# Weight-folding butterfly divided between GpSimd and VectorE in half-stages, with its completion marks and the lane prices of the scheduler revised

A Trainium2 kernel in raw Bass, reviewed for correctness before it was run.

## The reference

~~~python
import numpy as np
import jax
import jax.numpy as jnp
def _softmax(x, axis=-1):
    return jax.nn.softmax(x, axis=axis)
def _gelu(x):
    return jax.nn.gelu(x, approximate=True)
def _silu(x):
    return jax.nn.silu(x)
def _sigmoid(x):
    return jax.nn.sigmoid(x)
def _layernorm(x, axis=-1, eps=1e-05):
    m = jnp.mean(x, axis=axis, keepdims=True)
    v = jnp.var(x, axis=axis, keepdims=True)
    return (x - m) / jnp.sqrt(v + eps)
def _scatter_add(tgt, idx, src, axis=0):
    return tgt.at[idx].add(src)
def _segment_sum(src, seg, n):
    return jax.ops.segment_sum(src, seg, n)
kernel_name = 'mk_prb_d2_jaxref_r4_85ad11'
def setup_inputs(seed: int=0):
    np.random.seed(seed)
    _w = jnp.asarray
    def _L0_attn_setup():
        import jax, jax.numpy as jnp
        import numpy as np
        import math
        B, N, D, H = (1, 1024, 256, 16)
        HS = D // H
        NEG_INF = -10000.0
        key = jax.random.key(seed)
        k1, k2, k3, k4, k5 = jax.random.split(key, 5)
        return {'encodings': jax.random.normal(k1, (B, N, D), dtype=jnp.float32), 'attn_W': jax.random.normal(k2, (D, 3 * D), dtype=jnp.float32) * 0.02, 'attn_b': jax.random.normal(k3, (3 * D,), dtype=jnp.float32) * 0.02, 'out_W': jax.random.normal(k4, (D, D), dtype=jnp.float32) * 0.02, 'out_b': jax.random.normal(k5, (D,), dtype=jnp.float32) * 0.02}
    _L0_attn_in = _L0_attn_setup()
    def _L0_ffn_setup():
        import jax, jax.numpy as jnp
        import numpy as np
        B, S, H, E = (4, 512, 256, 8)
        key = jax.random.key(seed)
        k1, k2, k3 = jax.random.split(key, 3)
        scale_w = 1.0 / np.sqrt(H)
        return {'x': jax.random.normal(k1, (B, S, H), dtype=jnp.float32), 'router_w': jax.random.normal(k2, (H, E), dtype=jnp.float32) * scale_w, 'router_b': jnp.zeros((E,), dtype=jnp.float32), 'expert_w': jax.random.normal(k3, (E, H, H), dtype=jnp.float32) * scale_w, 'expert_b': jnp.zeros((E, H), dtype=jnp.float32)}
    _L0_ffn_in = _L0_ffn_setup()
    def _L1_attn_setup():
        import jax, jax.numpy as jnp
        import numpy as np
        EPS = 1e-06
        N_HEADS = 16
        def _project_static(x):
            sp = jnp.clip(x[..., 1:], -8.0, 8.0)
            x0 = jnp.sqrt(1.0 + jnp.sum(sp * sp, axis=-1, keepdims=True) + EPS)
            return jnp.concatenate([x0, sp], axis=-1)
        def _inner_static(x, y):
            return -x[..., 0] * y[..., 0] + jnp.sum(x[..., 1:] * y[..., 1:], axis=-1)
        def _log_map_approx(x, y):
            y = _project_static(y)
            xy = _inner_static(x, y)
            xy = jnp.minimum(xy, -(1.0 + EPS))[..., None]
            d = jnp.maximum(jnp.arccosh(jnp.maximum(-xy, 1.0 + EPS)), 0.001)
            dirv = y + xy * x
            dn = jnp.sqrt(jnp.maximum(_inner_static(dirv, dirv), EPS))[..., None]
            return d * dirv / (dn + EPS)
        def _dynamic_metric(x, mu, W1, b1, W2, b2):
            d = x.shape[-1]
            eta = jnp.ones((d,), x.dtype).at[0].set(-1.0)
            v = x - mu
            h = jnp.tanh(jnp.tanh(v @ W1.T + b1) @ W2.T + b2) * 0.1
            g = eta + h
            return jnp.concatenate([-jnp.abs(g[..., :1]), jnp.abs(g[..., 1:])], axis=-1)
        key = jax.random.key(seed)
        ks = jax.random.split(key, 9)
        B, T, d = (2, 512, 256)
        s = 0.02
        return {'x': jax.random.normal(ks[0], (B, T, d), jnp.float32), 'W1': jax.random.normal(ks[1], (2 * d, d), jnp.float32) * s, 'b1': jax.random.normal(ks[2], (2 * d,), jnp.float32) * s, 'W2': jax.random.normal(ks[3], (d, 2 * d), jnp.float32) * s, 'b2': jax.random.normal(ks[4], (d,), jnp.float32) * s, 'Wq': jax.random.normal(ks[5], (d, d), jnp.float32) * s, 'Wk': jax.random.normal(ks[6], (d, d), jnp.float32) * s, 'Wv': jax.random.normal(ks[7], (d, d), jnp.float32) * s, 'Wo': jax.random.normal(ks[8], (d, d), jnp.float32) * s}
    _L1_attn_in = _L1_attn_setup()
    def _L1_ffn_setup():
        import jax, jax.numpy as jnp
        import numpy as np
        D_MODEL = 256
        EXPANSION = 4
        D_HIDDEN = D_MODEL * EXPANSION
        NUM_STAGES = int(np.log2(D_HIDDEN))
        def butterfly(y, weights, dim):
            lead = y.shape[:-1]
            for stage in range(weights.shape[0]):
                s = 2 ** stage
                nb = dim // (2 * s)
                yr = y.reshape(*lead, nb, 2, s)
                a = yr[..., 0, :]
                b = yr[..., 1, :]
                w = weights[stage].reshape(nb, s, 2, 2)
                na = w[..., 0, 0] * a + w[..., 0, 1] * b
                nb2 = w[..., 1, 0] * a + w[..., 1, 1] * b
                y = jnp.stack([na, nb2], axis=-2).reshape(*lead, dim)
            return y
        key = jax.random.key(seed)
        ks = jax.random.split(key, 6)
        B, S = (4, 512)
        x = jax.random.normal(ks[0], (B, S, D_MODEL), jnp.float32)
        W_exp = jax.random.normal(ks[1], (D_MODEL, D_HIDDEN), jnp.float32) * 0.02
        b_exp = jnp.zeros((D_HIDDEN,), jnp.float32)
        up_weights = jax.random.normal(ks[2], (NUM_STAGES, D_HIDDEN // 2, 2, 2), jnp.float32) * 0.02
        up_bias = jnp.zeros((D_HIDDEN,), jnp.float32)
        down_weights = jax.random.normal(ks[3], (NUM_STAGES, D_HIDDEN // 2, 2, 2), jnp.float32) * 0.02
        W_con = jax.random.normal(ks[4], (D_HIDDEN, D_MODEL), jnp.float32) * 0.02
        b_con = jnp.zeros((D_MODEL,), jnp.float32)
        down_bias = jnp.zeros((D_MODEL,), jnp.float32)
        return dict(x=x, W_exp=W_exp, b_exp=b_exp, up_weights=up_weights, up_bias=up_bias, down_weights=down_weights, W_con=W_con, b_con=b_con, down_bias=down_bias)
    _L1_ffn_in = _L1_ffn_setup()
    _d = {'L0_attn_encodings': _L0_attn_in['encodings'], 'L0_attn_attn_W': _L0_attn_in['attn_W'], 'L0_attn_attn_b': _L0_attn_in['attn_b'], 'L0_attn_out_W': _L0_attn_in['out_W'], 'L0_attn_out_b': _L0_attn_in['out_b'], 'L0_ffn_router_w': _L0_ffn_in['router_w'], 'L0_ffn_router_b': _L0_ffn_in['router_b'], 'L0_ffn_expert_w': _L0_ffn_in['expert_w'], 'L0_ffn_expert_b': _L0_ffn_in['expert_b'], 'L1_attn_W1': _L1_attn_in['W1'], 'L1_attn_b1': _L1_attn_in['b1'], 'L1_attn_W2': _L1_attn_in['W2'], 'L1_attn_b2': _L1_attn_in['b2'], 'L1_attn_Wq': _L1_attn_in['Wq'], 'L1_attn_Wk': _L1_attn_in['Wk'], 'L1_attn_Wv': _L1_attn_in['Wv'], 'L1_attn_Wo': _L1_attn_in['Wo'], 'L1_ffn_W_exp': _L1_ffn_in['W_exp'], 'L1_ffn_b_exp': _L1_ffn_in['b_exp'], 'L1_ffn_up_weights': _L1_ffn_in['up_weights'], 'L1_ffn_up_bias': _L1_ffn_in['up_bias'], 'L1_ffn_down_weights': _L1_ffn_in['down_weights'], 'L1_ffn_W_con': _L1_ffn_in['W_con'], 'L1_ffn_b_con': _L1_ffn_in['b_con'], 'L1_ffn_down_bias': _L1_ffn_in['down_bias']}
    _x0 = _d['L0_attn_encodings']
    _d['L0_attn_encodings'] = jax.random.normal(jax.random.fold_in(jax.random.key(seed), 1), (8, 1024, 256), dtype=_x0.dtype)
    del _x0
    return _d
def reference(L0_attn_encodings, L0_attn_attn_W, L0_attn_attn_b, L0_attn_out_W, L0_attn_out_b, L0_ffn_router_w, L0_ffn_router_b, L0_ffn_expert_w, L0_ffn_expert_b, L1_attn_W1, L1_attn_b1, L1_attn_W2, L1_attn_b2, L1_attn_Wq, L1_attn_Wk, L1_attn_Wv, L1_attn_Wo, L1_ffn_W_exp, L1_ffn_b_exp, L1_ffn_up_weights, L1_ffn_up_bias, L1_ffn_down_weights, L1_ffn_W_con, L1_ffn_b_con, L1_ffn_down_bias):
    def _L0_attn_ref(encodings, attn_W, attn_b, out_W, out_b):
        import jax, jax.numpy as jnp
        import numpy as np
        import math
        B, N, D, H = (1, 1024, 256, 16)
        HS = D // H
        NEG_INF = -10000.0
        b, n, d = encodings.shape
        qkv = encodings @ attn_W + attn_b
        qkv = qkv.reshape(b, n, H, 3 * HS).transpose(0, 2, 1, 3)
        q, k, v = jnp.split(qkv, 3, axis=-1)
        scores = jnp.einsum('bhki,bhqi->bhkq', k, q) / math.sqrt(HS)
        mask = jnp.arange(n)[:, None] <= jnp.arange(n)[None, :]
        scores = jnp.where(mask, scores, jnp.float32(NEG_INF))
        prob = jax.nn.softmax(scores, axis=2)
        combined = jnp.einsum('bhkq,bhkl->bhql', prob, v)
        out = combined.transpose(0, 2, 1, 3).reshape(b, n, d)
        return out @ out_W + out_b
    def _L0_ffn_ref(x, router_w, router_b, expert_w, expert_b):
        import jax, jax.numpy as jnp
        import numpy as np
        B, S, H, E = (4, 512, 256, 8)
        b, s, h = x.shape
        xt = x.reshape(b * s, h)
        logits = xt @ router_w + router_b
        probs = jax.nn.softmax(logits, axis=-1)
        gate = jnp.max(probs, axis=-1)
        idx = jnp.argmax(probs, axis=-1)
        out_all = jnp.einsum('th,ehd->ted', xt, expert_w) + expert_b[None, :, :]
        e_out = jnp.take_along_axis(out_all, idx[:, None, None], axis=1)[:, 0, :]
        y = gate[:, None] * e_out
        return y.reshape(b, s, h)
    def _L1_attn_ref(x, W1, b1, W2, b2, Wq, Wk, Wv, Wo):
        import jax, jax.numpy as jnp
        import numpy as np
        EPS = 1e-06
        N_HEADS = 16
        def _project_static(x):
            sp = jnp.clip(x[..., 1:], -8.0, 8.0)
            x0 = jnp.sqrt(1.0 + jnp.sum(sp * sp, axis=-1, keepdims=True) + EPS)
            return jnp.concatenate([x0, sp], axis=-1)
        def _inner_static(x, y):
            return -x[..., 0] * y[..., 0] + jnp.sum(x[..., 1:] * y[..., 1:], axis=-1)
        def _log_map_approx(x, y):
            y = _project_static(y)
            xy = _inner_static(x, y)
            xy = jnp.minimum(xy, -(1.0 + EPS))[..., None]
            d = jnp.maximum(jnp.arccosh(jnp.maximum(-xy, 1.0 + EPS)), 0.001)
            dirv = y + xy * x
            dn = jnp.sqrt(jnp.maximum(_inner_static(dirv, dirv), EPS))[..., None]
            return d * dirv / (dn + EPS)
        def _dynamic_metric(x, mu, W1, b1, W2, b2):
            d = x.shape[-1]
            eta = jnp.ones((d,), x.dtype).at[0].set(-1.0)
            v = x - mu
            h = jnp.tanh(jnp.tanh(v @ W1.T + b1) @ W2.T + b2) * 0.1
            g = eta + h
            return jnp.concatenate([-jnp.abs(g[..., :1]), jnp.abs(g[..., 1:])], axis=-1)
        B, T, d = x.shape
        h, dh = (N_HEADS, d // N_HEADS)
        mu = jnp.zeros((d,), x.dtype).at[0].set(1.0)
        mu = jnp.broadcast_to(mu, (B, T, d))
        v = _log_map_approx(mu, x)
        q = (v @ Wq.T).reshape(B, T, h, dh).transpose(0, 2, 1, 3)
        k = (v @ Wk.T).reshape(B, T, h, dh).transpose(0, 2, 1, 3)
        vv = (v @ Wv.T).reshape(B, T, h, dh).transpose(0, 2, 1, 3)
        g_x = _dynamic_metric(x, mu, W1, b1, W2, b2)
        gh = g_x.reshape(B, T, h, dh).transpose(0, 2, 1, 3)
        sc = jnp.einsum('bhqd,bhkd->bhqk', q * gh, k) / jnp.sqrt(jnp.asarray(dh, x.dtype))
        at = jax.nn.softmax(sc, axis=-1)
        out = jnp.einsum('bhqk,bhkd->bhqd', at, vv).transpose(0, 2, 1, 3).reshape(B, T, d)
        out = out @ Wo.T
        return _project_static(_project_static(mu) + out * 0.1)
    def _L1_ffn_ref(x, W_exp, b_exp, up_weights, up_bias, down_weights, W_con, b_con, down_bias):
        import jax, jax.numpy as jnp
        import numpy as np
        D_MODEL = 256
        EXPANSION = 4
        D_HIDDEN = D_MODEL * EXPANSION
        NUM_STAGES = int(np.log2(D_HIDDEN))
        def butterfly(y, weights, dim):
            lead = y.shape[:-1]
            for stage in range(weights.shape[0]):
                s = 2 ** stage
                nb = dim // (2 * s)
                yr = y.reshape(*lead, nb, 2, s)
                a = yr[..., 0, :]
                b = yr[..., 1, :]
                w = weights[stage].reshape(nb, s, 2, 2)
                na = w[..., 0, 0] * a + w[..., 0, 1] * b
                nb2 = w[..., 1, 0] * a + w[..., 1, 1] * b
                y = jnp.stack([na, nb2], axis=-2).reshape(*lead, dim)
            return y
        h = jnp.einsum('bsd,dh->bsh', x, W_exp) + b_exp
        h = butterfly(h, up_weights, D_HIDDEN)
        h = jax.nn.gelu(h + up_bias, approximate=False)
        h = butterfly(h, down_weights, D_HIDDEN)
        y = jnp.einsum('bsh,hd->bsd', h, W_con) + b_con
        return y + down_bias
    x = L0_attn_encodings
    xn = _layernorm(x, axis=-1)
    x = x + _L0_attn_ref(xn, L0_attn_attn_W, L0_attn_attn_b, L0_attn_out_W, L0_attn_out_b) + _L0_ffn_ref(xn, L0_ffn_router_w, L0_ffn_router_b, L0_ffn_expert_w, L0_ffn_expert_b)
    xn = _layernorm(x, axis=-1)
    x = x + _L1_attn_ref(xn, L1_attn_W1, L1_attn_b1, L1_attn_W2, L1_attn_b2, L1_attn_Wq, L1_attn_Wk, L1_attn_Wv, L1_attn_Wo) + _L1_ffn_ref(xn, L1_ffn_W_exp, L1_ffn_b_exp, L1_ffn_up_weights, L1_ffn_up_bias, L1_ffn_down_weights, L1_ffn_W_con, L1_ffn_b_con, L1_ffn_down_bias)
    return x
_drawn_inputs = setup_inputs
def setup_inputs(seed=0):
    import zlib
    import numpy as np
    out = dict(_drawn_inputs(seed))
    spreads = {'L0_ffn_router_b': (0.0, 0.1),
     'L0_ffn_expert_b': (0.0, 0.548),
     'L1_ffn_b_exp': (0.0, 0.1),
     'L1_ffn_up_bias': (0.0, 0.1),
     'L1_ffn_b_con': (0.0, 0.652),
     'L1_ffn_down_bias': (0.0, 0.667)}
    factors = {'L0_attn_attn_W': 6.815,
     'L0_attn_attn_b': 8.0,
     'L0_attn_out_W': 5.501,
     'L0_attn_out_b': 3.161,
     'L1_attn_W1': 64.0,
     'L1_attn_b1': 64.0,
     'L1_attn_W2': 64.0,
     'L1_attn_b2': 64.0,
     'L1_attn_Wq': 64.0,
     'L1_attn_Wk': 64.0,
     'L1_attn_Wv': 56.909,
     'L1_attn_Wo': 56.172}
    for name, (base, spread) in spreads.items():
        noise = np.random.default_rng([zlib.crc32(name.encode()), seed]).standard_normal(out[name].shape)
        drawn = base * np.exp(spread * noise) if base else spread * noise
        out[name] = jnp.asarray(drawn.astype(out[name].dtype))
    for name, factor in factors.items():
        out[name] = (out[name] * factor).astype(out[name].dtype)
    return out
~~~

## The kernel before

This version passed the check below.

Parts that the change does not touch are left out, as marked.

~~~python
from contextlib import ExitStack
import numpy as np
import concourse.bass as bass
from concourse import mybir
F32 = mybir.dt.float32
BF16 = mybir.dt.bfloat16
ALU = mybir.AluOpType
ACT = mybir.ActivationFunctionType
AX = mybir.AxisListType.X
P = 128
NB, T, D = 8, 1024, 256
H, HS = 16, 16
QH = 4
NQ = H // QH
TT = T // P
KC = D // P
NE = 8
FH = 1024
HT = FH // P
MH = 2 * D
MT = MH // P
STAGES = 10
HALF = 512
BLK = HS
Q_ORDER = (0, 0, 1, 0, 2, 1)
K_ORDER = (0, 1, 0, 2, 0, 1)
SROWS = BLK * len(Q_ORDER)
MROWS = 3
SCALE = HS ** -0.5
NEG = -1.0e30
BIG = 3.0e38
VC = HS + 1
LN_EPS = 1e-5
EPS = 1e-6
FIRST_AHEAD = 1.3
BUTTER_RATE = 0.25
class Counter:
    def __init__(self, sem):
        self.sem, self.n = sem, 0
    def add(self, by):
        self.n += by
        return self, self.n
class Lane:
    cost = 0.0
    def __init__(self, name, counter, price):
        self.name, self.counter, self.queue, self.known, self.price = name, counter, [], {}, price
    def wait(self, *marks):
        for m in marks:
            if m is None:
                continue
            counter, value = m
            if self.known.get(id(counter), 0) < value:
                self.known[id(counter)] = value
                self.queue.append(lambda eng, s=counter.sem, v=value: eng.wait_ge(s, v))
    def do(self, fn, *marks, done=None, by=1, signal=True, price=None):
        self.wait(*marks)
        Lane.cost += self.price if price is None else price
        if not signal:
            self.queue.append(lambda eng: fn(eng))
            return None
        counter = done or self.counter
        mark = counter.add(by)
        self.queue.append(lambda eng, s=counter.sem: fn(eng).then_inc(s, by))
        return mark
    def run(self, eng):
        for step in self.queue:
            step(eng)
class Memory:
    def __init__(self, nc, ctx):
        self.nc, self.ctx, self.held = nc, ctx, {}
    def get(self, name, make):
        if name not in self.held:
            self.held[name] = make()
        return self.held[name]
def two_layers(mem, a, out, plan):
    nc, ctx = mem.nc, mem.ctx
    def sb(name, shape, dt=F32):
        return mem.get(name, lambda: ctx.enter_context(nc.sbuf_tensor(name, shape, dt)))
    def bank(name):
        return mem.get(name, lambda: ctx.enter_context(nc.psum_tensor(name, [P, HALF], F32)))
    def sem(name):
        return Counter(mem.get(name, lambda: ctx.enter_context(nc.semaphore(name))))
    pe = Lane("pe", sem("pe_done"), 60)
    act = Lane("act", sem("act_done"), 100)
    dve = Lane("dve", sem("dve_done"), 100)
    pool = Lane("pool", sem("pool_done"), 100)
    sp = Lane("sp", None, 20)
    pe_scores, pe_max = sem("pe_scores"), sem("pe_max")
    act_exp, dve_max = sem("act_exp"), sem("dve_max")
    weights_in = sem("weights_in")
    def load(dst, src, counter, *marks):
        return sp.do(lambda e: e.dma_start(dst, src), *marks, done=counter, by=16)
    max_bank = [bank("max0"), bank("max1")]
    score_bank = [bank("score0"), bank("score1")]
    pv_bank = bank("pv")
    chain_bank = bank("chain")
    bulk_banks = [bank("bulk0"), bank("bulk1")]
    max_free, score_free = [None, None], [None, None]
    free = {"chain": None, 0: None, 1: None, "pv": None}
    ident, ident_bf = sb("ident", [P, P]), sb("ident_bf", [P, P], BF16)
    causal = sb("causal", [P, P], BF16)
    ones_row = sb("ones_row", [1, P])
    power = sb("power", [P, 2, TT])
    w0qk, b0qk = sb("w0qk", [P, KC, NQ, P]), sb("b0qk", [P, NQ])
    w0v, b0v = sb("w0v", [P, KC, D]), sb("b0v", [P, D])
    w0o, b0o = sb("w0o", [P, KC, D]), sb("b0o", [1, D])
    rw, rb = sb("rw", [P, KC, NE]), sb("rb", [P, NE])
    expert_b = sb("expert_b", [NE, D])
    first_wins = sb("first_wins", [P, TT, NE])
    w1qk, w1v, w1o = sb("w1qk", [P, KC, NQ, P]), sb("w1v", [P, KC, D]), sb("w1o", [P, KC, D])
    wm1, bm1, wm1c = sb("wm1", [P, KC, MH]), sb("bm1", [P, MT]), sb("wm1c", [P, MT])
    wm2, bm2, eta = sb("wm2", [P, MT, 2, P]), sb("bm2", [P, 2]), sb("eta", [P, 2])
    wexp, bexp = sb("wexp", [P, KC, FH]), sb("bexp", [P, HT])
    upb = sb("upb", [P, HT])
    wcon = sb("wcon", [P, HT, D])
# ... lines 116 to 119 left out
    values = [sb(f"values{i}", [P, TT, H, VC]) for i in range(2)]
    prob = [sb(f"prob{i}", [P, QH, HALF]) for i in range(2)]
    srcT = [sb(f"srcT{i}", [P, KC, T]) for i in range(2)]
    normT = sb("normT", [P, KC, T])
    acc = [sb(f"acc{i}", [P, TT, D]) for i in range(2)]
    tok = [sb(f"tok{i}", [P, TT, D]) for i in range(2)]
    part = [sb(f"part{i}", [P, T], BF16) for i in range(3)]
    rest, gated = sb("rest", [P, HALF]), sb("gated", [P, HALF])
    hid = sb("hid", [P, 4 * HALF])
    metric = sb("metric", [P, 2, T])
    turned, headsT = sb("turned", [P, HALF]), sb("headsT", [P, HALF])
    maxes = [sb(f"maxes{i}", [P, 2, QH, TT]) for i in range(2)]
    negmax = sb("negmax", [P, QH * TT])
# ... lines 133 to 136 left out
    rstd = sb("rstd", [P, TT])
    recip = sb("recip", [P, 4, QH])
    logit = sb("logit", [P, TT, NE])
    lwork = sb("lwork", [P, TT, NE])
    lmax, lsum = sb("lmax", [P, TT]), sb("lsum", [P, TT])
    gate_w = [sb(f"gate_w{i}", [P, TT, NE]) for i in range(2)]
    gateT = sb("gateT", [NE, HALF])
    x1_dram = mem.get("x1", lambda: nc.dram_tensor("x1_scratch", [NB, P, TT, D], F32, kind="Internal").ap())
    bf_w = metric[:, :, :].rearrange("p a b -> p (a b)").rearrange("p (c j) -> p c j", c=4)
    bf_t = hid[:, :].rearrange("p (c j) -> p c j", c=4)
    bias_row, dbias = normT[0:1, 0, :], normT[0:1, 1, 0:D]
    def bcast(ap, n, p=P):
        return ap.rearrange("(o n) -> o n", o=1).to_broadcast((p, n))
    W = {}
    def weight(name, dst, src):
        W[name] = load(dst, src, weights_in)
    x_in = [sem("x_in0"), sem("x_in1")]
    acc_out = [sem("acc_out0"), sem("acc_out1")]
    x_dram = a["x"].rearrange("b (t p) d -> b p t d", p=P, t=TT)
    out_dram = out.rearrange("b (t p) d -> b p t d", p=P, t=TT)
# ... lines 157 to 166 left out
    weight("eb", expert_b[:], a["expert_b"])
    weight("wexp", wexp[:], a["wexp"])
    weight("bexp", bias_row, a["b_exp"])
    weight("upb", upb[:], a["upb"])
    weight("bcon", bcon[:], a["b_con"])
# ... lines 172 to 175 left out
    weight("m1", wm1[:], a["wm1"])
    weight("bm1", bm1[:], a["bm1"])
    weight("m1c", wm1c[:], a["wm1c"])
    weight("m2", wm2[:], a["wm2"])
    weight("bm2", bm2[:], a["bm2"])
    all_weights = (weights_in, weights_in.n)
    zeroed = pool.do(lambda e: e.memset(ident[:], 0.0))
    id_ready = pool.do(lambda e: e.affine_select(out=ident[:], in_=ident[:], compare_op=ALU.not_equal,
                                                 fill=1.0, base=0, pattern=[[-1, P]],
                                                 channel_multiplier=1), zeroed)
    zeroed = pool.do(lambda e: e.memset(ident_bf[:], 0.0))
    idb_ready = pool.do(lambda e: e.affine_select(out=ident_bf[:], in_=ident_bf[:], compare_op=ALU.not_equal,
                                                  fill=1.0, base=0, pattern=[[-1, P]],
                                                  channel_multiplier=1), zeroed)
    zeroed = pool.do(lambda e: e.memset(causal[:], 0.0))
    causal_ready = pool.do(lambda e: e.affine_select(out=causal[:], in_=causal[:], compare_op=ALU.is_ge,
                                                     fill=NEG, base=0, pattern=[[-1, P]],
                                                     channel_multiplier=1), zeroed)
    consts = []
    one = pool.do(lambda e: e.memset(ones_row[:], 1.0), causal_ready)
    pool.wait(one)
    consts.append(pool.do(lambda e: e.memset(power[:, 0, :], -0.5)))
    consts.append(pool.do(lambda e: e.memset(power[:, 1, :], 0.5)))
    for n in range(NE):
        consts.append(pool.do(lambda e, n=n: e.memset(first_wins[:, :, n:n + 1], float(NE - n))))
    consts.append(dve.do(lambda e: e.memset(eta[:], 1.0)))
    dve.do(lambda e: e.memset(eta[0:1, 0:1], -1.0), consts[-1])
    for i in range(2):
        consts.append(pool.do(lambda e, i=i: e.memset(values[i][:, :, :, HS:VC], 1.0)))
    for i in range(3):
        k_ones = dve.do(lambda e, i=i: e.memset(kstack[i][SROWS:SROWS + MROWS, :, :], 1.0))
    ready = consts[-1]
    free["pv"] = dve.do(lambda e: e.memset(pv_bank[:], 0.0))
    blocks = [(0, 0), (0, 1)]
    for b in range(NB - 2):
        blocks += [(1, b), (0, b + 2)]
    blocks += [(1, NB - 2), (1, NB - 1)]
    NBL = len(blocks)
    NP_ = NBL * NQ
    srcT_ready, values_ready, normT_ready, metric_ready = {}, {}, {}, {}
    srcT_read, values_read = [None, None], [None, None]
    normT_read = metric_read = hid_read = None
    tok_read, acc_ready = [None, None], {}
    stack_in, stackm_in = [sem(f"stack_in{i}") for i in range(3)], [sem(f"stackm_in{i}") for i in range(3)]
    stack_ready, stackm_ready, stack_read = {}, {}, [None, None, None]
    maxes_read = [None, None]
    state = {"parts_read": None, "rest_read": None, "gated_read": None, "turned_read": None,
             "mpart": None, "hid_read": None, "normT_read": None, "metric_read": [None, None],
             "x1": {}, "ffn": None, "experts": [None, None], "gateT_read": None,
             "gate_read": [None, None], "recip": None, "metric_hold": None}
    expert_in = [sem("expert_in0"), sem("expert_in1")]
    heads_out = {}
    def mm(bk, lhsT, rhs, start, stop, *marks, done=False, counter=None):
        n = 1
        for size in rhs.shape[1:]:
            n *= size
        return pe.do(lambda e: e.matmul(bk, lhsT, rhs, start=start, stop=stop), *marks,
                     signal=done, done=counter, price=n * (4 if rhs.dtype == F32 else 1) / 2.4)
    def small_op(lane, fn, *marks):
        return lane.do(fn, *marks)
    def transpose_block(src, src_ready, dst, dst_free):
        last = None
        for t in range(0, TT, 2):
            for i in range(4):
                tile, c = t + i // 2, i % 2
                marks = (free["chain"], src_ready, id_ready, ready) if i == 0 else ()
                m = pe.do(lambda e, i=i, tile=tile, c=c: e.transpose(
                    chain_bank[:, i * P:(i + 1) * P], src[:, tile, c * P:(c + 1) * P], ident[:]),
                    *marks, signal=(i == 3))
            yield True
            view = dst[:, :, t * P:(t + 2) * P].rearrange("p c (t n) -> p t c n", t=2)
            last = act.do(lambda e, view=view: e.copy(view, chain_bank[:].rearrange(
                "p (t c n) -> p t c n", t=2, c=2)), m, *dst_free)
            free["chain"] = last
            yield False
        return last
    def norm_job(bi):
# ... lines 253 to 262 left out
        m2 = dve.do(lambda e: e.tensor_scalar(rstd[:], mv[:, :, 1:2].rearrange("p t o -> p (t o)"),
                                              LN_EPS, None, ALU.add), m2)
        r = pool.do(lambda e: e.tensor_tensor(rstd[:], rstd[:], power[:, 0, :], ALU.pow), m2, ready)
        yield False
        for t in range(TT):
            xn = dve.do(lambda e, t=t: e.tensor_scalar(y[:, t, :], x[:, t, :], mv[:, t, 0:1],
                                                       rstd[:, t:t + 1], ALU.subtract, ALU.mult),
                        r, m2, tok_read[buf])
            if t % 2 == 1:
                yield False
        if layer == 0:
            srcT_ready[bi] = yield from transpose_block(y, xn, srcT[buf], (srcT_read[buf],))
            tok_read[buf] = (pe.counter, pe.counter.n)
            return
        normT_ready[bi] = yield from transpose_block(y, xn, normT, (state["normT_read"],))
        turned_all = (pe.counter, pe.counter.n)
        S = lambda i: small[:, i, :]
        for t in range(TT):
            cl = dve.do(lambda e, t=t: e.tensor_scalar(y[:, t, :], y[:, t, :], 8.0, -8.0, ALU.min, ALU.max),
                        turned_all, xn)
            if t % 2 == 1:
                yield False
        for t in range(TT):
            m = dve.do(lambda e, t=t: e.scalar_tensor_tensor(
                out=gated[:, 0:D - 1], in0=y[:, t, 1:D], scalar=1.0, in1=y[:, t, 1:D], op0=ALU.mult,
                op1=ALU.mult, accum_out=small[:, 0, t:t + 1]), cl, state["gated_read"])
            state["gated_read"] = m
            if t % 2 == 1:
                yield False
        m = dve.do(lambda e: e.tensor_scalar(S(1), S(0), 1.0, EPS, ALU.add, ALU.add), m)
        m = pool.do(lambda e: e.tensor_tensor(S(2), S(1), power[:, 1, :], ALU.pow), m)
        yield False
        m = dve.do(lambda e: e.tensor_scalar(S(3), S(2), 1.0 + EPS, None, ALU.max), m)
        m = dve.do(lambda e: e.tensor_scalar(S(4), S(3), 1.0, None, ALU.subtract), m)
        m = dve.do(lambda e: e.scalar_tensor_tensor(out=S(5), in0=S(3), scalar=1.0, in1=S(4),
                                                    op0=ALU.add, op1=ALU.mult), m)
        m = pool.do(lambda e: e.tensor_tensor(S(6), S(5), power[:, 1, :], ALU.pow), m)
        m5 = dve.do(lambda e: e.tensor_tensor(S(7), S(2), S(3), ALU.subtract), m)
        yield False
        m = dve.do(lambda e: e.tensor_tensor(S(6), S(6), S(3), ALU.add), m)
        ln = act.do(lambda e: e.activation(S(8), S(6), ACT.Ln), m)
        m = dve.do(lambda e: e.tensor_tensor(S(9), S(7), S(7), ALU.mult), m5)
        m = dve.do(lambda e: e.tensor_tensor(S(9), S(0), S(9), ALU.subtract), m)
        m = dve.do(lambda e: e.tensor_scalar(S(9), S(9), EPS, None, ALU.max), m)
        m = pool.do(lambda e: e.tensor_tensor(S(10), S(9), power[:, 1, :], ALU.pow), m)
        yield False
        m = dve.do(lambda e: e.tensor_scalar(S(10), S(10), EPS, None, ALU.add), m)
        m = dve.do(lambda e: e.reciprocal(S(10), S(10)), m)
        m = dve.do(lambda e: e.scalar_tensor_tensor(out=S(11), in0=S(8), scalar=1e-3, in1=S(10),
# ... lines 312 to 345 left out
    def router_job(bi):
        buf = bi % 2
        G = gate_w[buf]
# ... lines 349 to 374 left out
    def next_bulk():
        state["bulk"] = i = 1 - state.get("bulk", 1)
        return i, bulk_banks[i]
    def experts_job(bi, quarter):
        buf = bi % 2
        for ex in range(2 * quarter, 2 * quarter + 2):
            s = ex % 2
            win = load(w_expert[s][:], a["expert_w"][ex], expert_in[s], state["experts"][s])
            for t in range(0, TT, 2):
                bk_i, bulk = next_bulk()
                for i in range(2):
                    for c in range(KC):
                        m = mm(bulk[:, i * D:(i + 1) * D], srcT[buf][:, c, (t + i) * P:(t + i + 1) * P],
                               w_expert[s][:, c, :], c == 0, c == KC - 1, free[bk_i], win,
                               srcT_ready[bi], done=(i == 1 and c == KC - 1))
                        yield True
                state["experts"][s] = m
                for i in range(2):
                    key = ("moe", bi, t + i)
                    last = dve.do(lambda e, i=i, t=t, ex=ex, bulk=bulk: e.scalar_tensor_tensor(
                        out=acc[buf][:, t + i, :], in0=bulk[:, i * D:(i + 1) * D],
                        scalar=gate_w[buf][:, t + i, ex:ex + 1], in1=acc[buf][:, t + i, :],
                        op0=ALU.mult, op1=ALU.add), m, state["gate_ready", bi], state.get(key))
                    state[key] = last
                free[bk_i] = last
# ... lines 400 to 402 left out
    def quad_job(n):
        bi, quad = divmod(n, NQ)
        layer, _ = blocks[bi]
        buf, slot = bi % 2, n % 3
        w = w0qk if layer == 0 else w1qk
        q0 = 0 if quad % 2 == 0 else 64
        k0 = 64 - q0
        for half in range(2):
            cols = slice(half * HALF, (half + 1) * HALF)
            for c in range(KC):
                m = mm(chain_bank[:], w[:, c, quad, :], srcT[buf][:, c, cols], c == 0, c == KC - 1,
                       free["chain"], srcT_ready[bi], all_weights, done=(c == KC - 1))
                yield True
            if layer == 0:
                bias = b0qk[:, quad:quad + 1]
                hi = act.do(lambda e, cols=cols, bias=bias: e.activation(
                    part[0][:, cols], chain_bank[:], ACT.Identity, bias=bias), m, state["parts_read"], all_weights)
                r = dve.do(lambda e, cols=cols, bias=bias: e.scalar_tensor_tensor(
                    out=rest[:], in0=chain_bank[:], scalar=bias, in1=part[0][:, cols],
                    op0=ALU.add, op1=ALU.subtract), hi, state["rest_read"])
                free["chain"] = r
            else:
                g = metric[q0:q0 + 64, quad // 2, cols]
                a1 = dve.do(lambda e, g=g: e.tensor_tensor(gated[q0:q0 + 64, :], chain_bank[q0:q0 + 64, :], g,
                                                           ALU.mult), m, metric_ready[bi, quad // 2], state["gated_read"])
                a2 = act.do(lambda e: e.copy(gated[k0:k0 + 64, :], chain_bank[k0:k0 + 64, :]), m, state["gated_read"])
                state["metric_read"][quad // 2] = a1
                pe.wait(a1)
                free["chain"] = a2
                hi = dve.do(lambda e, cols=cols: e.tensor_copy(part[0][:, cols], gated[:]), a1, a2, state["parts_read"])
                r = pool.do(lambda e, cols=cols: e.tensor_tensor(rest[:], gated[:], part[0][:, cols], ALU.subtract),
                            hi, state["rest_read"])
                state["gated_read"] = r
            mid = pool.do(lambda e, cols=cols: e.tensor_scalar(part[1][:, cols], rest[:], 1.0, 0.0, ALU.mult, ALU.add),
                          r, state["parts_read"])
            lo = pool.do(lambda e, cols=cols: e.tensor_tensor(part[2][:, cols], rest[:], part[1][:, cols], ALU.subtract),
                         mid, state["parts_read"])
            state["rest_read"] = lo
            yield False
        srcT_read[buf] = m
        for i, (pq, pk) in enumerate(zip(Q_ORDER, K_ORDER)):
            rows = slice(i * BLK, (i + 1) * BLK)
            load(qstack[slot][rows, :, :], part[pq][q0:q0 + 64, :], stack_in[slot], hi, lo, stack_read[slot])
            mark = load(kstack[slot][rows, :, :], part[pk][k0:k0 + 64, :], stack_in[slot])
        stack_ready[n] = mark
        state["parts_read"] = mark
        yield False
    def metric_job(bi):
        hidden = hid[:].rearrange("p (m n) -> p m n", m=MT)
        for half in range(2):
            cols = slice(half * HALF, (half + 1) * HALF)
            for mt in range(MT):
                bk_i, bulk = next_bulk()
                for c in range(KC):
                    m = mm(bulk[:], wm1[:, c, mt * P:(mt + 1) * P], normT[:, c, cols], c == 0, c == KC - 1,
                           free[bk_i], normT_ready[bi], all_weights, done=(c == KC - 1))
                    yield True
                th = act.do(lambda e, mt=mt, bulk=bulk: e.activation(hidden[:, mt, :], bulk[:], ACT.Tanh,
                                                          bias=bm1[:, mt:mt + 1]), m, state["hid_read"], state["bm1_ready"])
                free[bk_i] = th
                yield False
            for pair in range(2):
                bk_i, bulk = next_bulk()
                for kt in range(MT):
                    m = mm(bulk[:], wm2[:, kt, pair, :], hidden[:, kt, :], kt == 0, kt == MT - 1,
                           free[bk_i], th, done=(kt == MT - 1))
                    yield True
                g = metric[:, pair, cols]
                t2 = act.do(lambda e, g=g, pair=pair, bulk=bulk: e.activation(g, bulk[:], ACT.Tanh, bias=bm2[:, pair:pair + 1]),
                            m, state["metric_read"][pair], state["metric_hold"])
                free[bk_i] = t2
                metric_ready[bi, pair] = dve.do(lambda e, g=g, pair=pair: e.tensor_scalar(
                    g, g, 0.1, eta[:, pair:pair + 1], ALU.mult, ALU.add), t2, ready)
                yield False
            state["hid_read"] = m
        state["normT_read"] = m
    def ffn_job(bi, quarters):
        buf = bi % 2
        Q = T // 4
        hidden = hid[:].rearrange("p (h n) -> p h n", h=HT)
        for q in quarters:
            cols = slice(q * Q, (q + 1) * Q)
            for ht in range(0, HT, 2):
                bk_i, bulk = next_bulk()
                for i in range(2):
                    for c in range(KC):
                        m = mm(bulk[:, i * Q:(i + 1) * Q], wexp[:, c, (ht + i) * P:(ht + i + 1) * P],
                               normT[:, c, cols], c == 0, c == KC - 1, free[bk_i], normT_ready[bi],
                               state["ffn_ready"], state["ffn_ready2"], done=(i == 1 and c == KC - 1))
                        yield True
                ev = dve.do(lambda e, ht=ht, bulk=bulk: e.tensor_tensor(
                    hidden[:, ht:ht + 2, :], bulk[:].rearrange("p (h n) -> p h n", h=2),
                    bexp[:, ht:ht + 2].rearrange("p (h o) -> p h o", o=1).to_broadcast((P, 2, Q)), ALU.add),
                    m, state["hid_read"], state["ffn_bias"])
                free[bk_i] = ev
                yield False
            state["normT_read"] = m
            ge = act.do(lambda e: e.activation(hid[:], hid[:], ACT.Gelu), ev)
            yield False
            bk_i, bulk = next_bulk()
            for i in range(2):
                for ht in range(HT):
                    m = mm(bulk[:, i * D:(i + 1) * D], hidden[:, ht, i * P:(i + 1) * P], wcon[:, ht, :],
                           ht == 0, False, free[bk_i], ge)
                    yield True
                m = mm(bulk[:, i * D:(i + 1) * D], ones_row[:], bcon[:], False, True, state["bcon_ready"],
                       ready, done=(i == 1))
            state["hid_read"] = m
            yield True
            view = acc[buf][:, 2 * q:2 * q + 2, :]
            last = dve.do(lambda e, view=view, bulk=bulk: e.tensor_tensor(view, bulk[:].rearrange("p (t d) -> p t d", t=2),
                                                               view, ALU.add), m, acc_loaded[bi])
            free[bk_i] = last
            yield False
        acc_ready[bi] = last
    butterfly_in, wcon_in = sem("butterfly_in"), sem("wcon_in")
    def butterfly_job():
        bw_in = butterfly_in
        temp = [None]
        done = all_weights
        wread = None
        for stage in range(STAGES):
            s = 2 ** stage
            win = load(bf_w, a["up"][stage].rearrange("(o c) j -> o c j", o=1).to_broadcast((P, 4, FH // 2)),
                       bw_in, wread)
            for tile in range(KC + 1):
                p = P if tile < KC else 1
                y = (wexp[:, tile, :] if tile < KC else bias_row).rearrange("p (n a s) -> p n a s", a=2, s=s)
                done, wread = yield from butterfly_stage(p, y, s, (0, 1, 2, 3), win, done, wread)
        state["ffn_ready"] = done
        for ht in range(HT):
            m = pe.do(lambda e, ht=ht: e.transpose(chain_bank[:, ht:ht + 1], bias_row[0:1, ht * P:(ht + 1) * P],
                                                   ident[0:1, 0:1]), free["chain"], state["ffn_ready"],
                      signal=(ht == HT - 1))
        yield True
        state["ffn_bias"] = dve.do(lambda e: e.tensor_tensor(bexp[:], chain_bank[:, 0:HT], upb[:], ALU.add), m, all_weights)
        free["chain"] = state["ffn_bias"]
        state["bcon_ready"] = dve.do(lambda e: e.tensor_tensor(bcon[:], bcon[:], dbias, ALU.add), all_weights)
        wt_in = wcon_in
        held = [normT[:, i, :] for i in range(KC)]
        for i in range(KC):
            dn = load(held[i], a["wconT"][i * P:(i + 1) * P, :], wt_in, m, state["bcon_ready"])
        done_t = dn
        for stage in reversed(range(STAGES)):
            s = 2 ** stage
            win = load(bf_w, a["down"][stage].rearrange("(o c) j -> o c j", o=1).to_broadcast((P, 4, FH // 2)),
                       bw_in, wread)
            for tile in range(KC):
                y = held[tile].rearrange("p (n a s) -> p n a s", a=2, s=s)
                done_t, wread = yield from butterfly_stage(P, y, s, (0, 2, 1, 3), win, done_t, wread)
        for ht in range(0, HT, 2):
            for i in range(2):
                for tile in range(KC):
                    m = pe.do(lambda e, i=i, tile=tile, ht=ht: e.transpose(
                        chain_bank[:, (i * 2 + tile) * P:(i * 2 + tile + 1) * P],
                        held[tile][:, (ht + i) * P:(ht + i + 1) * P], ident[:]), free["chain"], done_t, dn, id_ready,
                        signal=(i == 1 and tile == 1))
            yield True
            last = act.do(lambda e, ht=ht: e.copy(wcon[:, ht:ht + 2, :], chain_bank[:].rearrange("p (h d) -> p h d", h=2)), m)
            free["chain"] = last
            yield False
        state["normT_read"] = m
        state["ffn_ready2"] = last
        state["bm1_ready"] = dve.do(lambda e: e.tensor_tensor(bm1[:], bm1[:], wm1c[:], ALU.subtract), all_weights)
        state["hid_read"] = wread
        state["metric_hold"] = wread
        yield False
    def butterfly_stage(p, y, s, order, win, ydone, wread):
        va, vb = y[:, :, 0, :], y[:, :, 1, :]
        sh = lambda v: v.rearrange("p (n s) -> p n s", s=s)
        for i, src in enumerate((va, vb, va, vb)):
            m = dve.do(lambda e, i=i, src=src: e.tensor_tensor(sh(bf_t[0:p, i, :]), src, sh(bf_w[0:p, order[i], :]),
                                                                ALU.mult), win, ydone, wread)
            if i % 2 == 1:
                yield False
        r = dve.do(lambda e: e.tensor_tensor(va, sh(bf_t[0:p, 0, :]), sh(bf_t[0:p, 1, :]), ALU.add), m)
        r = dve.do(lambda e: e.tensor_tensor(vb, sh(bf_t[0:p, 2, :]), sh(bf_t[0:p, 3, :]), ALU.add), m)
        yield False
        return r, r
    def load_job(bi):
        layer, b = blocks[bi]
        buf = bi % 2
        src = x_dram[b] if layer == 0 else x1_dram[b]
        acc_loaded[bi] = load(acc[buf][:], src, x_in[buf], state.get(("stored", buf)),
                              state["x1"].get(b) if layer == 1 else None)
        yield False
    def finish_job(bi):
        layer, b = blocks[bi]
        buf = bi % 2
        O = tok[buf]
        w = w0o if layer == 0 else w1o
        for t in range(0, TT, 2):
            if layer == 0 and t % 4 == 0:
                for i in range(4):
                    m = pe.do(lambda e, i=i, t=t: e.transpose(
                        chain_bank[0:NE, i * P:(i + 1) * P], gate_w[buf][:, t + i, :], ident[:]),
                        free["chain"], state["gate_ready", bi], id_ready, signal=(i == 3))
                state["gate_read"][buf] = m
                yield True
                gates = dve.do(lambda e: e.tensor_copy(gateT[:], chain_bank[0:NE, :]), m, state["gateT_read"])
                free["chain"] = gates
                yield False
            for i in range(4):
                m = pe.do(lambda e, i=i, t=t: e.transpose(
                    chain_bank[:, i * P:(i + 1) * P], O[:, t + i // 2, (i % 2) * P:(i % 2 + 1) * P], ident[:]),
                    free["chain"], heads_out[bi], signal=(i == 3))
            tok_read[buf] = m
            yield True
            ev = act.do(lambda e: e.copy(turned[:], chain_bank[:]), m, state["turned_read"])
            free["chain"] = ev
            yield True
            for i in range(2):
                for c in range(KC):
                    last = layer == 1 and c == KC - 1
                    m = mm(chain_bank[:, i * D:(i + 1) * D], turned[:, (2 * i + c) * P:(2 * i + c + 1) * P], w[:, c, :],
                           c == 0, last, ev, free["chain"], done=(last and i == 1))
                    yield True
                if layer == 0:
                    mm(chain_bank[:, i * D:(i + 1) * D], ones_row[:], b0o[:], False, False, ready)
                    m = mm(chain_bank[:, i * D:(i + 1) * D], gateT[:, (t % 4 + i) * P:(t % 4 + i + 1) * P], expert_b[:],
                           False, True, gates, done=(i == 1))
            state["turned_read"] = m
            if layer == 0:
# ... lines 626 to 629 left out
            if layer == 0:
                last = dve.do(lambda e, view=view, pv=pv: e.tensor_tensor(view, pv, view, ALU.add), m, acc_ready[bi])
                free["chain"] = last
            else:
                g2 = gated[:].rearrange("p (t d) -> p t d", t=2)
                z = dve.do(lambda e: e.tensor_scalar(gated[:], chain_bank[:], 0.1, 8.0, ALU.mult, ALU.min), m, state["gated_read"])
                free["chain"] = z
                z = dve.do(lambda e: e.tensor_scalar(gated[:], gated[:], -8.0, None, ALU.max), z)
                for i in range(2):
                    sq = dve.do(lambda e, i=i: e.scalar_tensor_tensor(
                        out=rest[:, 0:D - 1], in0=g2[:, i, 1:D], scalar=1.0, in1=g2[:, i, 1:D], op0=ALU.mult,
                        op1=ALU.mult, accum_out=zsum[:, i:i + 1]), z, state["rest_read"])
                    state["rest_read"] = sq
                sq = dve.do(lambda e: e.tensor_scalar(zsum[:], zsum[:], 1.0, EPS, ALU.add, ALU.add), sq)
                x0 = pool.do(lambda e: e.tensor_tensor(g2[:, :, 0:1], zsum[:].rearrange("p (t o) -> p t o", o=1),
                                                       power[:, 1, 0:2].rearrange("p (t o) -> p t o", o=1), ALU.pow), sq, z)
                yield True
                last = dve.do(lambda e, view=view, g2=g2: e.tensor_tensor(view, g2, view, ALU.add), x0, acc_ready[bi])
                state["gated_read"] = last
            dst = x1_dram[b] if layer == 0 else out_dram[b]
            store = sp.do(lambda e, view=view, dst=dst, t=t: e.dma_start(dst[:, t:t + 2, :], view), last,
                          done=acc_out[buf], by=16)
            yield False
        state[("stored", buf)] = store
# ... lines 654 to 656 left out
    def heads_job(n, hq):
        bi, quad = divmod(n, NQ)
        O = tok[bi % 2]
        for i in range(4):
            m = pe.do(lambda e, i=i: e.transpose(chain_bank[:, i * P:(i + 1) * P], headsT[:, i * P:(i + 1) * P], ident[:]),
                      free["chain"], state["headsT"], signal=(i == 3))
        state["headsT_read"] = m
        yield True
        bk = chain_bank[:].rearrange("p (t h r) -> p t h r", t=4, h=QH)
        rc = dve.do(lambda e: e.reciprocal(recip[:].rearrange("p t (h o) -> p t h o", o=1), bk[:, :, :, HS:HS + 1]),
                    m, state["recip"])
        dst = O[:, hq * 4:hq * 4 + 4, quad * 64:(quad + 1) * 64].rearrange("p t (h d) -> p t h d", h=QH)
# ... lines 669 to 674 left out
    def maxes_job(n):
        slot, mb = n % 3, n % 2
        M = maxes[mb]
# ... lines 678 to 757 left out
    def product(n, hq, kt, nk, c0, pb, masked):
        bi, quad = divmod(n, NQ)
        V = values[bi % 2]
# ... lines 761 to 907 left out
def kernel(**inputs):
    import concourse.bacc as bacc
    from concourse.bass_utils import run_bass_kernel_spmd
    g = {k: np.asarray(v) for k, v in inputs.items()}
    def rows(w):
        return w.reshape(w.shape[0] // P, P, -1).transpose(1, 0, 2)
    def quad_cols(w):
# ... lines 915 to 958 left out
    for name, v in host.items():
        v = np.ascontiguousarray(v)
        arrays["in_" + name] = v
        aps[name] = nc.dram_tensor("in_" + name, v.shape, mybir.dt.from_np(v.dtype), kind="ExternalInput").ap()
    out = nc.dram_tensor("out", (NB, T, D), F32, kind="ExternalOutput").ap()
# ... lines 964 to 967 left out
~~~

## The change

The butterfly that folds the up and down stage weights into `wexp`, the bias row and the transposed `wcon` ran entirely on VectorE. This version gives the first 128-row tile to GpSimd, and the second tile with the bias row to VectorE. Each stage is cut into two halves of 256 pairs, so that both lanes have their own scratch inside `hid` while sharing one set of stage weights in `metric`. Completion becomes a pair of marks, one per lane, and the prices of the three elementwise lanes rise to 400 so that the job interleaving reflects their real cost.

~~~diff
--- before.py
+++ after.py
@@ -80,11 +80,11 @@
         return mem.get(name, lambda: ctx.enter_context(nc.psum_tensor(name, [P, HALF], F32)))
     def sem(name):
         return Counter(mem.get(name, lambda: ctx.enter_context(nc.semaphore(name))))
     pe = Lane("pe", sem("pe_done"), 60)
-    act = Lane("act", sem("act_done"), 100)
-    dve = Lane("dve", sem("dve_done"), 100)
-    pool = Lane("pool", sem("pool_done"), 100)
+    act = Lane("act", sem("act_done"), 400)
+    dve = Lane("dve", sem("dve_done"), 400)
+    pool = Lane("pool", sem("pool_done"), 400)
     sp = Lane("sp", None, 20)
     pe_scores, pe_max = sem("pe_scores"), sem("pe_max")
     act_exp, dve_max = sem("act_exp"), sem("dve_max")
     weights_in = sem("weights_in")
@@ -221,9 +221,9 @@
     maxes_read = [None, None]
     state = {"parts_read": None, "rest_read": None, "gated_read": None, "turned_read": None,
              "mpart": None, "hid_read": None, "normT_read": None, "metric_read": [None, None],
              "x1": {}, "ffn": None, "experts": [None, None], "gateT_read": None,
-             "gate_read": [None, None], "recip": None, "metric_hold": None}
+             "gate_read": [None, None], "recip": None,}
     expert_in = [sem("expert_in0"), sem("expert_in1")]
     heads_out = {}
     def mm(bk, lhsT, rhs, start, stop, *marks, done=False, counter=None):
         n = 1
@@ -457,9 +457,9 @@
                     m = mm(bulk[:], wm1[:, c, mt * P:(mt + 1) * P], normT[:, c, cols], c == 0, c == KC - 1,
                            free[bk_i], normT_ready[bi], all_weights, done=(c == KC - 1))
                     yield True
                 th = act.do(lambda e, mt=mt, bulk=bulk: e.activation(hidden[:, mt, :], bulk[:], ACT.Tanh,
-                                                          bias=bm1[:, mt:mt + 1]), m, state["hid_read"], state["bm1_ready"])
+                                                          bias=bm1[:, mt:mt + 1]), m, state["hid_read"], state["bm1_ready"], *state["butterfly_done"])
                 free[bk_i] = th
                 yield False
             for pair in range(2):
                 bk_i, bulk = next_bulk()
@@ -468,9 +468,9 @@
                            free[bk_i], th, done=(kt == MT - 1))
                     yield True
                 g = metric[:, pair, cols]
                 t2 = act.do(lambda e, g=g, pair=pair, bulk=bulk: e.activation(g, bulk[:], ACT.Tanh, bias=bm2[:, pair:pair + 1]),
-                            m, state["metric_read"][pair], state["metric_hold"])
+                            m, state["metric_read"][pair])
                 free[bk_i] = t2
                 metric_ready[bi, pair] = dve.do(lambda e, g=g, pair=pair: e.tensor_scalar(
                     g, g, 0.1, eta[:, pair:pair + 1], ALU.mult, ALU.add), t2, ready)
                 yield False
@@ -487,9 +487,9 @@
                 for i in range(2):
                     for c in range(KC):
                         m = mm(bulk[:, i * Q:(i + 1) * Q], wexp[:, c, (ht + i) * P:(ht + i + 1) * P],
                                normT[:, c, cols], c == 0, c == KC - 1, free[bk_i], normT_ready[bi],
-                               state["ffn_ready"], state["ffn_ready2"], done=(i == 1 and c == KC - 1))
+                               state["ffn_ready"], state["ffn_ready1"], state["ffn_ready2"], done=(i == 1 and c == KC - 1))
                         yield True
                 ev = dve.do(lambda e, ht=ht, bulk=bulk: e.tensor_tensor(
                     hidden[:, ht:ht + 2, :], bulk[:].rearrange("p (h n) -> p h n", h=2),
                     bexp[:, ht:ht + 2].rearrange("p (h o) -> p h o", o=1).to_broadcast((P, 2, Q)), ALU.add),
@@ -517,23 +517,20 @@
         acc_ready[bi] = last
     butterfly_in, wcon_in = sem("butterfly_in"), sem("wcon_in")
     def butterfly_job():
         bw_in = butterfly_in
-        temp = [None]
-        done = all_weights
-        wread = None
+        weights_read = ()
+        done = (all_weights, all_weights)
         for stage in range(STAGES):
-            s = 2 ** stage
             win = load(bf_w, a["up"][stage].rearrange("(o c) j -> o c j", o=1).to_broadcast((P, 4, FH // 2)),
-                       bw_in, wread)
-            for tile in range(KC + 1):
-                p = P if tile < KC else 1
-                y = (wexp[:, tile, :] if tile < KC else bias_row).rearrange("p (n a s) -> p n a s", a=2, s=s)
-                done, wread = yield from butterfly_stage(p, y, s, (0, 1, 2, 3), win, done, wread)
-        state["ffn_ready"] = done
+                       butterfly_in, *weights_read)
+            done = yield from butterfly_stage(stage, ((pool, wexp[:, 0, :]), (dve, wexp[:, 1, :]), (dve, bias_row)),
+                                              (0, 1, 2, 3), win, done, weights_read)
+            weights_read = done
+        state["ffn_ready"], state["ffn_ready1"] = done
         for ht in range(HT):
             m = pe.do(lambda e, ht=ht: e.transpose(chain_bank[:, ht:ht + 1], bias_row[0:1, ht * P:(ht + 1) * P],
-                                                   ident[0:1, 0:1]), free["chain"], state["ffn_ready"],
+                                                   ident[0:1, 0:1]), free["chain"], state["ffn_ready1"],
                       signal=(ht == HT - 1))
         yield True
         state["ffn_bias"] = dve.do(lambda e: e.tensor_tensor(bexp[:], chain_bank[:, 0:HT], upb[:], ALU.add), m, all_weights)
         free["chain"] = state["ffn_bias"]
@@ -541,45 +538,54 @@
         wt_in = wcon_in
         held = [normT[:, i, :] for i in range(KC)]
         for i in range(KC):
             dn = load(held[i], a["wconT"][i * P:(i + 1) * P, :], wt_in, m, state["bcon_ready"])
-        done_t = dn
+        done = (dn, dn)
         for stage in reversed(range(STAGES)):
-            s = 2 ** stage
             win = load(bf_w, a["down"][stage].rearrange("(o c) j -> o c j", o=1).to_broadcast((P, 4, FH // 2)),
-                       bw_in, wread)
-            for tile in range(KC):
-                y = held[tile].rearrange("p (n a s) -> p n a s", a=2, s=s)
-                done_t, wread = yield from butterfly_stage(P, y, s, (0, 2, 1, 3), win, done_t, wread)
+                       butterfly_in, *weights_read)
+            done = yield from butterfly_stage(stage, ((pool, held[0]), (dve, held[1])), (0, 2, 1, 3), win, done,
+                                              weights_read)
+            weights_read = done
         for ht in range(0, HT, 2):
             for i in range(2):
                 for tile in range(KC):
                     m = pe.do(lambda e, i=i, tile=tile, ht=ht: e.transpose(
                         chain_bank[:, (i * 2 + tile) * P:(i * 2 + tile + 1) * P],
-                        held[tile][:, (ht + i) * P:(ht + i + 1) * P], ident[:]), free["chain"], done_t, dn, id_ready,
+                        held[tile][:, (ht + i) * P:(ht + i + 1) * P], ident[:]), free["chain"], *done, id_ready,
                         signal=(i == 1 and tile == 1))
             yield True
             last = act.do(lambda e, ht=ht: e.copy(wcon[:, ht:ht + 2, :], chain_bank[:].rearrange("p (h d) -> p h d", h=2)), m)
             free["chain"] = last
             yield False
         state["normT_read"] = m
         state["ffn_ready2"] = last
         state["bm1_ready"] = dve.do(lambda e: e.tensor_tensor(bm1[:], bm1[:], wm1c[:], ALU.subtract), all_weights)
-        state["hid_read"] = wread
-        state["metric_hold"] = wread
-        yield False
-    def butterfly_stage(p, y, s, order, win, ydone, wread):
-        va, vb = y[:, :, 0, :], y[:, :, 1, :]
-        sh = lambda v: v.rearrange("p (n s) -> p n s", s=s)
-        for i, src in enumerate((va, vb, va, vb)):
-            m = dve.do(lambda e, i=i, src=src: e.tensor_tensor(sh(bf_t[0:p, i, :]), src, sh(bf_w[0:p, order[i], :]),
-                                                                ALU.mult), win, ydone, wread)
-            if i % 2 == 1:
-                yield False
-        r = dve.do(lambda e: e.tensor_tensor(va, sh(bf_t[0:p, 0, :]), sh(bf_t[0:p, 1, :]), ALU.add), m)
-        r = dve.do(lambda e: e.tensor_tensor(vb, sh(bf_t[0:p, 2, :]), sh(bf_t[0:p, 3, :]), ALU.add), m)
-        yield False
-        return r, r
+        state["butterfly_done"] = weights_read
+        yield False
+    def butterfly_stage(stage, tiles, order, win, done, before):
+        s = 2 ** stage
+        result = {}
+        for half in range(2):
+            for lane, rows in tiles:
+                p = rows.shape[0]
+                y = rows.rearrange("p (n a s) -> p n a s", a=2, s=s)
+                n, w = y.shape[1], min(s, HALF // 2)
+                ns = slice(half * n // 2, (half + 1) * n // 2) if n > 1 else slice(0, 1)
+                ss = slice(0, s) if n > 1 else slice(half * w, (half + 1) * w)
+                va, vb = y[:, ns, 0, ss], y[:, ns, 1, ss]
+                t = bf_t[:, 0:2, :] if lane is pool else bf_t[:, 2:4, :]
+                t = t.rearrange("p a b -> p (a b)").rearrange("p (i n s) -> p i n s", i=4, s=w)
+                wt = bf_w[:, :, half * HALF // 2:(half + 1) * HALF // 2].rearrange("p i (n s) -> p i n s", s=w)
+                ydone = done[0] if lane is pool else done[1]
+                for i, src in enumerate((va, vb, va, vb)):
+                    m = lane.do(lambda e, i=i, src=src, t=t, wt=wt, p=p: e.tensor_tensor(
+                        t[0:p, i], src, wt[0:p, order[i]], ALU.mult), win, ydone, result.get(lane.name), *before)
+                lane.do(lambda e, t=t, va=va, p=p: e.tensor_tensor(va, t[0:p, 0], t[0:p, 1], ALU.add), m)
+                result[lane.name] = lane.do(lambda e, t=t, vb=vb, p=p: e.tensor_tensor(
+                    vb, t[0:p, 2], t[0:p, 3], ALU.add), m)
+                yield False
+        return result["pool"], result["dve"]
     def load_job(bi):
         layer, b = blocks[bi]
         buf = bi % 2
         src = x_dram[b] if layer == 0 else x1_dram[b]
~~~

## The check

The check is the build for the chip, then a run in the instruction-level simulator with its race detector on. The run must end, and the outputs must be finite and agree with the reference within bounds. The ways it can end:

A. it passes
B. a data race: two accesses to the same memory (SBUF, PSUM or DRAM) that nothing orders, a PSUM bank conflict among them
C. a semaphore race: a wait that different increments can meet, or an increment or clear that is not ordered with a wait and can change what the wait sees
D. deadlock or hang: instructions wait on each other for ever, whether the build finds the cycle, the simulator stops, or the run times out
E. NaN or inf turns up in an output or on the way
F. wrong values: finite, but they differ from the reference by more than the check allows
G. a read of memory that was never written or still holds another tile's data, or an access out of bounds
H. the build refuses the kernel: no space, an operand or instruction that the hardware rules do not allow, or a check of the builder such as low-precision accumulation
I. the chip stops the program with an error

## The review, before the run

**Indices.** `y` is `[p, n, 2, s]` with `n = 512/s`.
- For `s <= 256`, `ns` takes `n/2` blocks and `ss` all of `s`, which is 256 pairs per half.
- For stage 9, `n = 1`, so `ns = slice(0, 1)` and `ss` is 0:256 or 256:512, again 256 pairs.
- The weight's flat index is `n_idx*s + s_idx`, so columns `half*256 : half*256+256` of `bf_w` are the matching ones.
- `t` is 1024 columns cut as `i=4`, 256 each, with `w = min(s, 256)`. Source, weight and scratch shapes agree from stage 0 (`[p,256,1]`) to stage 9 (`[p,1,256]`).
- The halves touch disjoint pairs, so updating in place by halves is valid. Orders (0,1,2,3) and (0,2,1,3) are unchanged.

**Scratch `bf_t` (in `hid`).** GpSimd uses `bf_t[:, 0:2, :]` and VectorE uses `bf_t[:, 2:4, :]`, which are disjoint. VectorE shares its part between `wexp[:, 1, :]` and `bias_row`. Each tile's multiplies wait on `result.get(lane.name)`, the last add of that lane. Across stages they wait on `*before`. The adds wait on `m`, the fourth multiply. The lane counter cannot reach that value until all earlier butterfly instructions on the lane have incremented it, so all four products are covered.

**GpSimd against itself.** The Trainium skill's GPSIMD reference says that consecutive Pool instructions are no barrier between cores. Here every read-after-write and scratch reuse carries a wait on `pool_done`: `m`, `result`, then `done[0]` or, from the last up stage into the first down stage, `*before`.

**Stage weights `bf_w` (in `metric`).** The next load takes `*weights_read`, both lanes' last marks. `weights_read` carries over from the up loop to the first down load. Only one transfer is in flight on `butterfly_in`, at 16 per stage, so no partial count can satisfy a wait.

**`wexp`, `bias_row`, `held`.** Transposes of `bias_row` wait on `ffn_ready1`, the VectorE mark, which is its writer. The `wconT` loads wait on those transposes and on `bcon_ready`. `dn` is the second of two loads on `wcon_in`, value 32, so it covers both. Both lanes start from `(dn, dn)`. The final transposes wait on `*done`. `ffn_job` waits on `ffn_ready` and `ffn_ready1`, so both `wexp` tiles are complete.

**Dropped `metric_hold`.** `t2` overwrites `metric` on ScalarE. An earlier `th` in the same ScalarE queue waited on `*state["butterfly_done"]`, both lanes, so `t2` is ordered after every `bf_w` read.

**Dropped `hid_read` assignment.** `th` writes `hid` after both marks. If `ffn_job` came first, its matmuls wait on `ffn_ready2`. That is a ScalarE copy behind transposes that waited on both lanes, so `ev` is ordered transitively.

**`normT`.** `normT_read` is still the last transpose, which follows both final marks.

**Deadlock.** Every mark comes from a `do` earlier in trace order, and each queue is emitted in that order. No cycle can form under any interleaving.

**Closures.** `t`, `wt`, `src`, `va`, `vb` and `p` are bound as defaults. `order` does not change within a generator.

**Numerics and uninitialised reads.** The fp32 products and adds are the same as before. Scratch is written before it is read on the same `p` partitions. No GpSimd operand is in PSUM.

**Pacing.** This deserves the least trust. Butterfly instructions go from 300 to 600 (240 GpSimd, 360 VectorE), and each is priced 400 instead of 100. Its accounted cost rises from about 30,000 to 240,000, while its in-stage yields fall from 150 to 100. `metric_job` indexes `state["butterfly_done"]` directly, and layer-1 `norm_job` needs the final `normT_read`. Tracing either before the butterfly ends would give a build-time KeyError or an overwrite of `normT`. The hidden scheduler must finish it first. `state["bm1_ready"]` already imposed that deadline, and it is set with no yield before `butterfly_done`. The shown code cannot fully close this. The prices alter only trace order, while marks carry correctness.

Chances: A 0.82, B 0.05, C 0.01, D 0.02, E 0.01, F 0.03, G 0.01, H 0.05, I 0.00.

Forecast: A

## The result

The version passed the check.

## Which parts matter

Each of these was run through the same check:

- the change without its part at lines 84 to 86 (from `act = Lane("act", sem("act_done"), 100)`) of the kernel before: passed the check
- the change without its part at lines 225 to 461 (from `"gate_read": [None, None], "recip": None, "metric_hold": None}`) of the kernel before: passed the check

## Why

The version passed. The accesses below are ordered by lines of the change.

**Shared stage weights.** GpSimd and VectorE both read `bf_w`, and one transfer per stage overwrites it. The load carries `*weights_read`, and `butterfly_stage` returns `result["pool"], result["dve"]`, so the transfer waits for both lanes. The variable also carries the last up-stage marks into the first down-stage load. With only one lane's mark in `weights_read`, a stage's transfer could overwrite weights the other lane was still reading (not run).

**Scratch in `hid`.** `bf_t[:, 0:2, :] if lane is pool else bf_t[:, 2:4, :]` gives each lane 1024 columns, which is four products of 256. On VectorE, `wexp[:, 1, :]` and `bias_row` share one part. `result.get(lane.name)` makes each new set of products wait for the previous adds on that lane, across both tiles and halves. Giving both lanes the same part would have been a race between engines (not run).

**Products before sums.** The first add waits on `m`, the fourth multiply. The lane counter rises by one per butterfly instruction, so its value at `m` covers the other three. The second add needs no further wait and writes the other member of each pair.

**Halves.** For stages 0 to 8 the code splits the `n` blocks. For stage 9, `n` is 1 and it splits `s`. Either way the weight columns are `half*256` to `half*256+256`, and each in-place update touches only its own pairs.

**`bias_row`.** VectorE writes it, and TensorE's transposes wait on `state["ffn_ready1"]`, the VectorE mark. Keeping `ffn_ready`, now the GpSimd mark, would have left that read without its writer's mark (not run).

**`hid` and `metric` after the butterfly.** The version dropped `metric_hold` and the butterfly's assignment to `hid_read`, and put `*state["butterfly_done"]` on `th`. The run without the part at lines 225 to 461 lacks that new wait and still passed, so it is not what the check depends on.

The code shows another path. The `wcon` transposes wait on `*done`, both lanes' final marks. The ScalarE copies into `wcon` wait on those transposes and stand earlier in ScalarE's queue than any `th` traced after the butterfly. `th` also waits on a matmul that waits on `normT_ready`. For the first layer-1 block that in turn comes from copies that waited on `normT_read`, the last of those transposes. VectorE is covered once more by `bm1_ready`.

**Prices.** The run with the three lane prices left at 100 also passed. The value 400 is therefore not needed for this check. Prices feed `Lane.cost`; waits are built from the marks held at the moment an instruction is traced.

**What is not settled.** The scheduler that consumes the yields is left out. The pass shows that the butterfly was traced before `metric_job` needed `state["butterfly_done"]`. With prices at 100 the pass still shows that. It does not show how much margin there is, or whether either price improves time. No run removed the waits on `weights_read`, `result` or `ffn_ready1`.

## On a chip

The simulator pass does not show how long the butterfly takes on a chip. The Trainium skill's SBUF page says that a VectorE instruction with two SBUF inputs and a GpSimd instruction that reads SBUF block one another on a shared port, and every butterfly multiply and add has two SBUF inputs. That is a question of speed; nothing shown points to a difference in values.

## The review in hindsight

The forecast was right. The deciding step was following both lanes' marks to every reuse: the `bf_w` load through `*weights_read`, the separate scratch parts, and the final transposes through `*done`.

One step was right but named only one of two orderings. For the dropped `metric_hold` the review said "An earlier `th` in the same ScalarE queue waited on `*state["butterfly_done"]`, both lanes, so `t2` is ordered after every `bf_w` read." That is true of this version, but the run without that wait passed. The review had already found the other path for `ffn_job`: "a ScalarE copy behind transposes that waited on both lanes". The same path covers `th` and `t2`, so the new wait is a second guard.

The pacing was named as the least trusted place, and its counts are right: 300 to 600 instructions, 150 to 100 in-stage yields. The review fairly said that the printed code could not close it. The runs close it for two settings, prices at 400 and at 100, and leave the margin open.

## What to carry to other kernels

When work moves from one engine to two, follow every former single mark and check that each reuse of a shared buffer waits for both engines, and that each reader of one tile waits for the engine that now writes it. When a wait is dropped or added, look for a second path through other engines' queues before calling it necessary: here a run without the added wait passed. A scheduler price can change the tracing order, and a wait takes the mark stored in `state` at that moment, so check that each mark is stored before it is read; here both price settings passed.
